# A change to a kernel

A Trainium2 kernel in raw Bass. Each change is traced through the code before it is run; then its result is given, and at the end why.

## The inputs

The reference program's inputs, by name, type and shape:

~~~text
L0_attn_hidden_states: float32 [32, 256, 128]
L0_attn_rel_pos: float32 [1]
L0_attn_Wq: float32 [128, 128]
L0_attn_Wk: float32 [128, 128]
L0_attn_Wv: float32 [128, 128]
L0_attn_Wo: float32 [128, 128]
L0_ffn_w_router: float32 [16, 128]
L0_ffn_gate_up_proj: float32 [16, 128, 512]
L0_ffn_down_proj: float32 [16, 256, 128]
L0_ffn_w_gate: float32 [256, 128]
L0_ffn_w_up: float32 [256, 128]
L0_ffn_w_down: float32 [128, 256]
L1_attn_Wq: float32 [128, 128]
L1_attn_bq: float32 [128]
L1_attn_Wk: float32 [128, 128]
L1_attn_bk: float32 [128]
L1_attn_Wv: float32 [128, 128]
L1_attn_bv: float32 [128]
L1_attn_Wo: float32 [128, 128]
L1_attn_bo: float32 [128]
L1_ffn_attention_mask: float32 [4, 1, 512, 512]
L1_ffn_position_ids: int32 [4, 512]
L1_ffn_router_w: float32 [128, 1]
L1_ffn_router_b: float32 [1]
L1_ffn_wq: float32 [128, 128]
L1_ffn_wk: float32 [128, 128]
L1_ffn_wv: float32 [128, 128]
L1_ffn_wo: float32 [128, 128]
L1_ffn_w1: float32 [128, 512]
L1_ffn_w2: float32 [512, 128]
L1_ffn_ln1: float32 [128]
L1_ffn_ln2: float32 [128]
~~~

## The kernel

This version passes the check below. Parts that the changes do not touch are left out, as marked.

~~~python
from contextlib import ExitStack
import numpy as np
import concourse.bass as bass
from concourse import mybir
F32 = mybir.dt.float32
BF16 = mybir.dt.bfloat16
I32 = mybir.dt.int32
U32 = mybir.dt.uint32
ALU = mybir.AluOpType
ACT = mybir.ActivationFunctionType
AX = mybir.AxisListType
P = 128
B, S, D = 32, 256, 128
TPS = S // P
NT = B * TPS
# ... lines 16 to 20 left out
NE = 16
# ... lines 22 to 25 left out
def after(engine, sem, count):
    if isinstance(count, int) and count <= 0:
# ... lines 28 to 32 left out
def pipeline(engine, steps, n, first):
# ... lines 34 to 37 left out
    for it in range(first):
        written(it)
    with engine.Fori(first // 2, n // 2) as k:
# ... lines 41 to 44 left out
    for it in range(n, n + 1 + max(lag for _, lag in steps)):
# ... lines 46 to 65 left out
def retention_phase(nc, w, keep):
    with Memory(nc) as m:
        x_sb, h2_all, h2T_all, logits_all = keep["x"], keep["h2"], keep["h2T"], keep["logits"]
        ident = keep["ident"]
# ... lines 70 to 155 left out
        FIRST_LOADS = ((ident, "ident"), (wq, "r_wq"), (wk, "r_wk"), (wv, "r_wv"), (q_scale, "q_scale"), (k_decay, "k_decay"))
# ... lines 157 to 161 left out
        def _(sp):
            for part, end in enumerate(X_PARTS):
                tiles = slice(TPS * X_PARTS[part - 1] if part else 0, TPS * end)
# ... lines 165 to 174 left out
        def _(pool):
# ... lines 176 to 190 left out
            def inv_std1(s, p, r):
                inv_std(s, p, mv1, stats1_done, ve1, minus_mean1, ve1_done, rstd1, rstd1_done, shift1, shift1_done, h_done)
                if isinstance(s, int) and s == 0:
# ... lines 194 to 197 left out
            def keep_h2(s, p, r):
                after(pool, h2_done, s + 1)
                if isinstance(s, int) and s == B - ZERO_TILES // TPS:
# ... lines 201 to 205 left out
            def decay_q(s, p, r):
                if isinstance(s, int) and s == 0:
# ... lines 208 to 216 left out
        def _(dve):
            def stats1_of(s, p, r):
                if isinstance(s, int) and s < FIRST:
                    for part, end in enumerate(X_PARTS):
                        if s == (X_PARTS[part - 1] if part else 0) or s == FIRST - 1 and end > FIRST:
# ... lines 222 to 231 left out
            def decayed_k(s, p, r):
                if isinstance(s, int) and s == 0:
# ... lines 234 to 242 left out
            def decay_scores(tile):
                def step(s, p, r):
                    if isinstance(s, int) and s == 0 and tile == 0:
# ... lines 246 to 272 left out
        def _(act):
            def prepare(s, p, r):
                if isinstance(s, int) and s == FIRST - 2:
# ... lines 276 to 293 left out
            def copy_qkv(s, p, r):
                if isinstance(s, int) and s == 0:
# ... lines 296 to 329 left out
        def _(pe):
            pe.wait_ge(loaded, LOADED)
            def transpose_h(s, p, r):
# ... lines 333 to 335 left out
                for t in range(TPS):
                    ins = nc.tensor.transpose(ps_turns[:, 0, t * P:(t + 1) * P], h[:, p, t], ident[:])
# ... lines 338 to 389 left out
            def transpose_h2(s, p, r):
# ... lines 391 to 393 left out
                for t in range(TPS):
                    ins = nc.tensor.transpose(ps_tail[:, t * P:(t + 1) * P], h2[:, p, t], ident[:])
# ... lines 396 to 405 left out
def constants():
# ... lines 407 to 416 left out
    return {"decay": f(decay), "q_decay": f(q_decay), "k_decay": f(k_decay), "own_head": f(own), "q_scale": f(q_scale),
            "ident": f(np.eye(P))}
# ... lines 419 to 428 left out
def mixture_phase(nc, w, keep):
    with Memory(nc) as m:
        x_sb, h2_all, h2T_all, logits = keep["x"], keep["h2"], keep["h2T"], keep["logits"]
        ident, w_up = keep["ident"], keep["expert_up"]
        sorted_in, y_rows, ids = keep["sorted_in"], keep["y_rows"], keep["ids"]
        before = m.sbuf("m_before", [P, P])
# ... lines 435 to 442 left out
        first = m.sbuf("m_first", [P, NT])
# ... lines 444 to 451 left out
        end = m.sbuf("m_end", [P, NE])
# ... lines 453 to 467 left out
        bank = [banks[:, i] for i in range(8)]
# ... lines 469 to 502 left out
        def _(sp):
            for to, name in ((before, "before"), (rank, "rank"), (tile_no, "tile_no"), (shared_up, "shared_up"),
                             (shared_down, "shared_down")):
                sp.dma_start(to[:], w[name]).then_inc(loaded, 16)
            sp.dma_start(w_down[:], w["ed"]).then_inc(down_loaded, 16)
            for name, to in keep["late"].items():
# ... lines 509 to 525 left out
            sp.wait_ge(late_loaded, 16 * len(keep["late"]))
        @block.gpsimd
        def _(pool):
# ... lines 529 to 548 left out
        def _(dve):
# ... lines 550 to 561 left out
            chained(nc.vector.tensor_reduce(first[:], work[:], AX.X, ALU.max))
            nc.vector.tensor_tensor(chosen[:], over_tiles(rank[:]), over_experts(first[:]),
# ... lines 564 to 575 left out
            chained(nc.vector.tensor_tensor_scan(end[:], ones[:, 0:NE], tiles[:], 0.0, ALU.mult, ALU.add))
            chained(nc.vector.tensor_tensor(base[:], end[:], tiles[:], ALU.subtract))
# ... lines 578 to 594 left out
            def find_experts(s, p, r):
                if not (isinstance(s, int) and s == 3):
                    return
                for half in range(2):
                    some = slice(half * NX // 2, (half + 1) * NX // 2)
                    reached = work[0:1, 0:NX // 2]
                    chained(nc.vector.tensor_tensor(reached, tile_no[:, some].unsqueeze(2).to_broadcast([1, NX // 2, NE]),
                                                    end[0:1].unsqueeze(1).to_broadcast([1, NX // 2, NE]), ALU.is_ge))
# ... lines 603 to 631 left out
        def _(act):
# ... lines 633 to 655 left out
        def _(pe):
# ... lines 657 to 672 left out
            def down(s, p, r):
                if isinstance(s, int) and s == 0:
# ... lines 675 to 686 left out
            def transpose_xe(t, p, r):
                after(pe, xe_loaded[p], 16 * (r + 1))
                after(pe, xeT_copied, t - 1)
                for j in range(PAIR):
                    ins = nc.tensor.transpose(bank[6 + p][:, j * P:(j + 1) * P], xe[:, p, j, 0:D], ident[:])
# ... lines 692 to 695 left out
            def read_experts(use, lag):
                def step(t, p, r):
                    turn = (p + lag) % 2
                    if turn == 0 or isinstance(t, int) and t == 0:
                        pairs = 2 - turn if not isinstance(t, int) else min(2 - turn, NX // PAIR - t)
                        _, values = nc.values_load_multi_w_load_instructions(
# ... lines 702 to 713 left out
            def transpose_hidden(t, p, r):
                after(pe, hidden_e_done, t + 1)
                after(pe, hiddenT_copied, t)
                for j in range(PAIR):
                    for f in range(EB):
                        ins = nc.tensor.transpose(bank[4][:, (j * EB + f) * P:(j * EB + f + 1) * P],
                                                  hidden_e[:, p, j, f * P:(f + 1) * P], ident[:])
# ... lines 721 to 744 left out
UNIT = 4
# ... lines 746 to 762 left out
def after_most(engine, sem, count, most):
    after(engine, sem, min(count, most) if isinstance(count, int) else count)
def attention_phase(nc, w, keep, out):
    with Memory(nc) as m:
        x_sb, given = keep["x"], keep["h2"]
        ident = keep["ident"]
        y_loaded = keep["y_loaded"]
        late = keep["late"]
        wq, wk, wv, wo = late["a_wq"], late["a_wk"], late["a_wv"], late["a_wo"]
        bq, bk, bv, bo, router = late["a_bq"], late["a_bk"], late["a_bv"], late["a_bo"], late["d_rw"]
# ... lines 773 to 790 left out
        part_dram = nc.dram_tensor("part_dram", (2, HALVES, SLOTS, AD, HH, S), BF16, kind="Internal").ap()
# ... lines 792 to 814 left out
        slots = [m.psum(f"a_slot{i}", [P, UNIT, S]) for i in range(3)]
# ... lines 816 to 872 left out
        def _(sp):
# ... lines 874 to 877 left out
            def store_parts(s, p, r):
                slots = lambda half, first, end: part_dram[p, half, first:end].rearrange("a d h s -> (d h) a s")
                rows = lambda half: part[half * HH * AD:(half + 1) * HH * AD, p].rearrange("r w a s -> r (w a) s")
                after(sp, part_step, 8 * s + 4)
                for half in range(HALVES):
                    after(sp, filled[p][half], twice(8 * FILLS, r))
                    sp.dma_start(slots(half, 2 * PARTS, SLOTS), rows(half)[:, PARTS:2 * PARTS - 1]
                                 ).then_inc(part_stored[p][half], 16)
                after(sp, part_step, 8 * (s + 1))
                for half in range(HALVES):
                    sp.dma_start(slots(half, 0, 2 * PARTS), rows(half)).then_inc(part_stored[p][half], 16)
# ... lines 889 to 922 left out
        def _(pool):
# ... lines 924 to 929 left out
            def add_given(s, p, r):
                if isinstance(s, int) and s < ROUNDS:
# ... lines 932 to 996 left out
        def _(dve):
# ... lines 998 to 1002 left out
            nc.vector.tensor_copy(ident_b[:], ident[:])
# ... lines 1004 to 1015 left out
            def maximum(j):
                half, t, g = j // 4, j % 4 // 2, j % 2
                def step(s, p, r):
# ... lines 1019 to 1021 left out
                    nc.vector.tensor_reduce(neg_max[:, p, half, t, g * UNIT:(g + 1) * UNIT], slots[SLOT_OF["m", j]][:],
# ... lines 1023 to 1037 left out
                after(dve, biased, s + 1)
                after(dve, y_done, s + 1)
                some = x_sb[:, bass.ds(s * TPS, TPS), :]
                nc.vector.tensor_tensor(some, some, ps_misc[:, 0:S].rearrange("p (t d) -> p t d", t=TPS), ALU.add
                                        ).then_inc(y_added, 1)
            def y_is_added(s, p, r):
                after(dve, y_added, s + 1)
            def stats3_of(s, p, r):
                for t in range(TPS):
                    nc.vector.bn_stats(stats3[:, p, t], x_sb[:, s * TPS + t, :]).then_inc(stats3_part, 1)
            def settle3(s, p, r):
                after(dve, stats3_part, TPS * (s + 1))
            def moments3(s, p, r):
                for t in range(TPS):
                    ins = nc.vector.bn_aggr(mv3[:, p, t], stats3[:, p, t])
                ins.then_inc(stats3_done, 1)
            def add_up(s, p, r):
                after(dve, product_done, s + 1)
                nc.vector.tensor_reduce(w_tok[:, bass.ds(s * TPS, TPS)], product[:, p], AX.X, ALU.add).then_inc(w_done, 1)
            pipeline(dve, [(maximum(0), 3), (add_y, 6), (given_added, 0), (maximum(1), 3), (y_is_added, 6),
                           (stats_of, 0), (maximum(2), 3), (settle, 0), (normalise(0), 5), (stats3_of, 6), (settle3, 6),
                           (maximum(3), 3), (moments3, 6), (moments, 0), (maximum(4), 3), (normalise(1), 5),
                           (maximum(5), 3), (add_up, 8), (maximum(6), 3), (maximum(7), 3)], B, ROUNDS)
        @block.scalar
        def _(act):
            act.wait_ge(preset_v, 3)
            nc.scalar.preload_act_table(ACT.Exp)
            def copy_hT(s, p, r):
                after(act, hT_done, s + 1)
                after(act, v_done, s - 1)
                nc.scalar.copy(hT[:, p], ps_misc[:, 0:S]).then_inc(hT_copied, 1)
            def copy_v(s, p, r):
                after(act, v_done, s + 1)
                after(act, v_padded, s - 1)
                nc.scalar.copy(v_tok[:, p], ps_misc[:, 0:S].rearrange("p (t d) -> p t d", t=TPS)).then_inc(v_copied, 1)
            def norm(s, p, r):
                after(act, shift_done, s + 1)
                after(act, hT_done, s - 1)
                for t in range(TPS):
                    ins = nc.scalar.activation(h[:, p, t], x_sb[:, s * TPS + t, :], ACT.Identity,
                                               bias=shift[:, p, t:t + 1], scale=rstd[:, p, t:t + 1])
                ins.then_inc(h_done, 1)
            def copy_qk(s, p, r):
                after(act, qk_done, s + 1)
                after(act, part_step, 8 * (s - 1))
                nc.scalar.activation(qk[:, p, 0], ps_misc[:, 0:S], ACT.Identity, bias=bq_scaled[:], scale=SCALE)
                nc.scalar.activation(qk[:, p, 1], ps_misc[:, S:], ACT.Identity, bias=bk[:]).then_inc(qk_copied, 1)
            def copy_maxT(half):
                def step(s, p, r):
                    after(act, maxT_done, HALVES * s + half + 1)
                    after(act, max_in[1 - p][half], 16 * (r + p))
                    nc.scalar.copy(max_T[:, half], ps_misc[:].bitcast(BF16)[0:PARTS * HH, 0:S]).then_inc(maxT_copied, 1)
                return step
            def exponential(j):
                def step(s, p, r):
                    after(act, e_filled, M_UNITS * s + j + 1)
                    after(act, o_done, AG * s + j // 2 - 1)
                    nc.scalar.activation(pT[:, j % PT_RING], slots[SLOT_OF["e", j]][:], ACT.Exp).then_inc(e_read, 1)
                return step
            def copy_o(half):
                def step(s, p, r):
                    after(act, o_done, AG * s + 2 * half + 2)
                    after(act, otok_done, TPS * s)
                    nc.scalar.copy(oT_pad[:, 2 * half:2 * half + 2], ps_o[:]).then_inc(o_copied, 1)
                return step
            def copy_oT(s, p, r):
                after(act, oT_done, s + 1)
                after(act, y_done, s - 1)
                nc.scalar.copy(oT[:, p], ps_misc[:, 0:S]).then_inc(oT_copied, 1)
            def norm3(s, p, r):
                after(act, shift3_done, s + 1)
                after(act, out_done, s - 1)
                for t in range(TPS):
                    ins = nc.scalar.activation(h3[:, p, t], x_sb[:, s * TPS + t, :], ACT.Identity,
                                               bias=shift3[:, p, t:t + 1], scale=rstd3[:, p, t:t + 1])
                ins.then_inc(h3_done, 1)
            e = [(exponential(j), 4) for j in range(M_UNITS)]
            pipeline(act, [e[0], e[1], (copy_maxT(1), 4), (copy_o(1), 5), (copy_hT, 1), e[2], e[3], (copy_qk, 1),
                           (norm3, 7), e[4], e[5], (copy_maxT(0), 3), (copy_o(0), 4), e[6], (copy_v, 1), (norm, 0),
                           e[7], (copy_oT, 5)], B, ROUNDS)
# ... lines 1118 to 1123 stand in the diff
                slot, at = SLOT_OF[kind, j], 2 * j + (kind == "e")
                s_m, s_e = (s, s - 1) if kind == "m" else (s + 1, s)
                back, unit = last_user("m", slot, at)
                after_most(pe, m_read, M_UNITS * (s_m - back) + unit + 1, ALL_M)
                back, unit = last_user("e", slot, at)
                after_most(pe, e_read, M_UNITS * (s_e - back) + unit + 1, ALL_E)
            def for_maximum(j):
                half, t, g = j // 4, j % 4 // 2, j % 2
                def step(s, p, r):
                    if j % 4 == 0:
                        after(pe, filled[p][half], 16 * FILLS * (r + 1))
                    free_slot("m", j, s)
                    for q in range(UNIT):
                        head = g * UNIT + q
                        ins = nc.tensor.matmul(slots[SLOT_OF["m", j]][:, q],
                                               q_stack[0:QK_ROWS, p, half, head, t * P:(t + 1) * P],
                                               k_stack[0:QK_ROWS, p, half, head], start=True, stop=True)
                    ins.then_inc(m_filled, 1)
                return step
            def for_exponential(j):
                half, g, t = j // 4, j % 4 // 2, j % 2
                def step(s, p, r):
                    if j % 4 == 0:
                        after(pe, max_in[p][half], 16 * (r + 1))
                    free_slot("e", j, s)
                    for q in range(UNIT):
                        head = g * UNIT + q
                        ins = nc.tensor.matmul(slots[SLOT_OF["e", j]][:, q],
                                               k_stack[0:EXP_ROWS, p, half, head, t * P:(t + 1) * P],
                                               q_stack[0:EXP_ROWS, p, half, head], start=True, stop=True)
                    ins.then_inc(e_filled, 1)
                return step
            def values(g):
                def step(s, p, r):
                    if g == 0:
                        after(pe, v_padded, s + 1)
                    if g % 2 == 0:
                        after(pe, o_copied, HALVES * s + g // 2)
                    after(pe, e_read, M_UNITS * s + 2 * g + 2)
                    for t in range(TPS):
                        for q in range(UNIT):
                            ins = nc.tensor.matmul(ps_o[q * APAD:(q + 1) * APAD, g % 2], v_pad[:, p, t, g * UNIT + q],
                                                   pT[:, (2 * g + t) % PT_RING, q], start=t == 0, stop=t == TPS - 1,
                                                   skip_group_check=True)
                    ins.then_inc(o_done, 1)
                return step
            TURNS = (("y", 6, y_added, 1, 0), ("max1", 4, maxT_copied, 2, 1), ("hT", 1, hT_copied, 1, 0),
                     ("token0", 5, otok_copied, 2, 0), ("qk", 1, qk_copied, 1, 0),
                     ("token1", 5, otok_copied, 2, 1), ("max0", 3, maxT_copied, 2, 0), ("v", 1, v_copied, 1, 0),
                     ("oT", 5, oT_copied, 1, 0))
            def misc_free(name, s):
                at = [turn[0] for turn in TURNS].index(name)
                lag = TURNS[at][1]
                for n, (_, other_lag, read, per, which) in enumerate(TURNS):
                    if isinstance(s, int) or n == (at - 1) % len(TURNS):
                        other = s + lag - other_lag - (1 if n >= at else 0)
                        if isinstance(s, int):
                            if other < 0:
                                continue
                            other = min(other, B - 1)
                        after(pe, read, per * other + which + 1)
            def transpose_h(s, p, r):
                after(pe, h_done, s + 1)
                misc_free("hT", s)
                for t in range(TPS):
                    ins = nc.tensor.transpose(ps_misc[:, t * P:(t + 1) * P], h[:, p, t], ident[:])
                ins.then_inc(hT_done, 1)
            def transpose_max(half):
                def step(s, p, r):
                    after(pe, max_step, 8 * s + 4 * half + 4)
                    misc_free(f"max{half}", s)
                    for t in range(TPS):
                        ins = nc.tensor.transpose(ps_misc[:].bitcast(BF16)[0:PARTS * HH, t * P:(t + 1) * P],
                                                  max_part[:, half, t].rearrange("p a h -> p (a h)"), ident_b[:])
                    ins.then_inc(maxT_done, 1)
                return step
            def by_token(t):
                def step(s, p, r):
                    if t == 0:
                        after(pe, o_copied, HALVES * (s + 1))
                    misc_free(f"token{t}", s)
                    for g in range(AG):
                        ins = nc.tensor.transpose(ps_misc[:, g * P:(g + 1) * P], oT_pad[:, g, t * P:(t + 1) * P],
                                                  ident[:])
# ... lines 1208 to 1213 stand in the diff
                nc.tensor.matmul(ps_misc[:, S:], wk[:], hT[:, p], start=True, stop=True).then_inc(qk_done, 1)
            def project_v(s, p, r):
                misc_free("v", s)
                for t in range(TPS):
                    ins = nc.tensor.matmul(ps_misc[:, t * D:(t + 1) * D], hT[:, p, t * P:(t + 1) * P], wv[:],
                                           start=True, stop=True)
                ins.then_inc(v_done, 1)
            def transpose_o(s, p, r):
                after(pe, otok_copied, TPS * (s + 1))
                misc_free("oT", s)
                for t in range(TPS):
                    ins = nc.tensor.transpose(ps_misc[:, t * P:(t + 1) * P],
                                              o_tok[:, p, t].rearrange("p h e -> p (h e)"), ident[:])
                ins.then_inc(oT_done, 1)
            def output(s, p, r):
                after(pe, oT_copied, s + 1)
                misc_free("y", s)
                for t in range(TPS):
                    ins = nc.tensor.matmul(ps_misc[:, t * D:(t + 1) * D], oT[:, p, t * P:(t + 1) * P], wo[:],
                                           start=True, stop=True)
                ins.then_inc(y_done, 1)
            M = [(for_maximum(j), 3) for j in range(M_UNITS)]
            E = [(for_exponential(j), 4) for j in range(M_UNITS)]
            pipeline(pe, [M[0], (output, 6), E[0], M[1], E[1], (transpose_max(1), 4), (values(3), 5), M[2],
                           (transpose_h, 1), E[2], (by_token(0), 5), M[3], E[3], (project_qk, 1), (values(0), 4), M[4],
                           E[4], (by_token(1), 5), M[5], E[5], (values(1), 4), (transpose_max(0), 3), M[6], E[6],
                           (project_v, 1), M[7], E[7], (transpose_o, 5), (values(2), 4)], B, ROUNDS)
def by_half(weight):
    return np.ascontiguousarray(weight.reshape(-1, HALVES, HH, AD).transpose(0, 1, 3, 2).reshape(-1, D))
SEL = S // 8
GB = P // SEL
G = B // GB
HG = 4
SPREADS = 4
FF = 512
FB = FF // P
LATE = {"a_wq": [P, D], "a_wk": [P, D], "a_wv": [P, D], "a_wo": [P, D], "a_bq": [P, 1], "a_bk": [P, 1], "a_bv": [P, D],
        "a_bo": [P, D], "d_rw": [P, D], "d_rb": [P, 1], "d_wqkv": [P, 3 * D], "d_wo": [P, AG, D],
        "d_ln1": [P, 1], "d_ln2": [P, 1], "d_own_head": [P, AH], "d_pick": [B, GB, G],
        "d_row": [P, G], "d_row_ids": [P, G], "d_real": [P, 1], "d_inv": [P, AD // 2], "d_column": [P, TPS]}
IDS = 4
RMS_EPS = 1e-6
TWO_PI = 2 * np.pi
C1 = 6.28125
C2 = float(np.float32(np.round((TWO_PI - C1) * 2.0 ** 21) / 2.0 ** 21))
C3 = float(TWO_PI - C1 - C2)
ROUND = 1.5 * 2.0 ** 23
def routed_phase(nc, w, keep, out):
    with Memory(nc) as m:
        work, w_tok = keep["h2"], keep["w_tok"]
        ident = keep["ident"]
        t = keep["late"]
        w1 = m.sbuf("d_w1", [P, FF])
        w2 = m.sbuf("d_w2", [P, FB, D])
        half_pow = m.sbuf("d_half_pow", [P, G])
        ones = m.sbuf("d_ones", [B, P])
        w_row = m.sbuf("d_w_row", [B, S])
        top = m.sbuf("d_top", [B, SEL])
        top_u = m.sbuf("d_top_u", [B, SEL], U32)
        top_i = m.sbuf("d_top_i", [B, SEL])
        coef_row = m.sbuf("d_coef_row", [B, SEL])
        spread_i = m.sbuf("d_spread_i", [B, B, SEL])
        row_f = m.sbuf("d_row_f", [P, G])
        rows = m.sbuf("d_rows", [P, G], I32)
        row_ids_f = m.sbuf("d_row_ids_f", [P, G])
        rows_ids = m.sbuf("d_rows_ids", [P, G], I32)
        w_sel = m.sbuf("d_w_sel", [P, G])
        coef = m.sbuf("d_coef", [P, G])
        one_hot = m.sbuf("d_one_hot", [P, TPS, B * SEL])
        flat = work[:].rearrange("p t w -> p (t w)")[:, 0:NT * D]
        half_flat = NT * D // 2
        prob = flat[:, 0:half_flat].rearrange("p (g h j) -> p g h j", g=G, h=AH)
        mask_rows = flat[:, half_flat:half_flat + G * S].rearrange("p (g s) -> p g s", g=G)
        mask_T = flat[:, half_flat + G * S:].rearrange("p (g c i) -> p g c i", g=G, c=TPS)
        hidden = flat[:, half_flat:].rearrange("p (f n) -> p f n", f=FB)
        mask = m.sbuf("d_mask", [P, G, SEL])
        pos = m.sbuf("d_pos", [P, G], I32)
        pos_f = m.sbuf("d_pos_f", [P, G])
        angle = m.sbuf("d_angle", [P, G, AD // 2])
        turns = m.sbuf("d_turns", [P, G, AD // 2])
# ... lines 1294 to 1315 left out
        ps = m.psum("d_ps", [P, G, 512])
# ... lines 1317 to 1338 left out
        qkv_done = m.sem("d_qkv_done")
        v_copied = m.sem("d_v_copied")
# ... lines 1341 to 1347 left out
        top_score_done = m.sem("d_top_score_done")
# ... lines 1349 to 1364 left out
        halves = [slice(half * HG, (half + 1) * HG) for half in range(2)]
        K = SEL - 1
        def subtract_max(engine, half):
            some = prob[:, halves[half], :, 0:K]
            return engine.tensor_tensor(some, some, top_score[:, halves[half]].unsqueeze(3).to_broadcast([P, HG, AH, K]),
                                        ALU.subtract)
        def normalise(engine, half):
            some = prob[:, halves[half], :, 0:K]
            return engine.tensor_tensor(some, some, total[:, halves[half]].unsqueeze(3).to_broadcast([P, HG, AH, K]),
# ... lines 1374 to 1386 left out
        def _(sp):
# ... lines 1388 to 1391 left out
        def _(pool):
# ... lines 1393 to 1412 left out
            pool.wait_ge(top_score_done, 1)
# ... lines 1414 to 1417 left out
            for g in range(G):
                pool.wait_ge(result_done, g // HG + 1)
                nc.gpsimd.indirect_dma_start(out, index(rows, g), square[:, g], None).then_inc(scattered, 16)
        @block.vector
        def _(dve):
# ... lines 1423 to 1429 left out
            chained(v.tensor_scalar(w_row[:], ps[0:B, 0, 0:S], t["d_rb"][0:B], None, ALU.add))
# ... lines 1431 to 1439 left out
            v.tensor_tensor(spread_i[:], top_i[:].unsqueeze(1).to_broadcast([B, B, SEL]),
                            ident[0:B, 0:B].unsqueeze(2).to_broadcast([B, B, SEL]), ALU.mult).then_inc(top_done, 1)
            dve.wait_ge(picked, 1)
            v.tensor_tensor(row_f[:], ps[:, 3, 0:G], t["d_row"][:], ALU.add)
            chained(v.tensor_tensor(row_ids_f[:], ps[:, 3, 0:G], t["d_row_ids"][:], ALU.add))
            v.tensor_copy(rows[:], row_f[:])
            v.tensor_copy(rows_ids[:], row_ids_f[:]).then_inc(picked_read, 1)
            v.tensor_scalar(w_sel[:], ps[:, 3, G:2 * G], t["d_real"][:], None, ALU.mult)
            v.tensor_copy(coef[:], ps[:, 3, 2 * G:3 * G])
            dve.wait_ge(picked, 2)
            for c in range(TPS):
                ins = v.tensor_scalar(one_hot[:, c].rearrange("p (a n) -> p a n", a=2), ps[:, 1:3],
# ... lines 1452 to 1492 left out
            for half in range(2):
                gs = slice(half * HG, (half + 1) * HG)
                dve.wait_ge(qkv_done, (half + 1) * HG)
                dve.wait_ge(v_copied, (half + 1) * HG)
                value = ps[:, gs, 0:2 * D].rearrange("p g (h e) -> p g h e", e=AD)
                v.tensor_tensor(qk[:, gs], value,
                                cos[:, gs].rearrange("p g u f -> p g (u f)").unsqueeze(2).to_broadcast([P, HG, 2 * AH, AD]),
                                ALU.mult)
                F = AD // 2
                for u in range(2):
                    ins = v.tensor_tensor(swapped[:, gs, :, u * F:(u + 1) * F], value[:, :, :, (1 - u) * F:(2 - u) * F],
                                          sin[:, gs, u].unsqueeze(2).to_broadcast([P, HG, 2 * AH, F]), ALU.mult)
# ... lines 1505 to 1510 left out
            for half, gs in enumerate(halves):
                dve.wait_ge(score_done, (half + 1) * HG)
                chained(v.tensor_tensor(prob[:, gs, :, 0:K],
                                        ps[:, gs].rearrange("p g (h j) -> p g h j", h=AH)[:, :, :, 0:K],
                                        mask[:, gs, 0:K].unsqueeze(2).to_broadcast([P, HG, AH, K]), ALU.add))
                v.tensor_reduce(top_score[:, gs], prob[:, gs, :, 0:K], AX.X, ALU.max).then_inc(top_score_done, 1)
            dve.wait_ge(top_score_done, 2)
            subtract_max(v, 1).then_inc(less_max_dve, 1)
            for half, gs in enumerate(halves):
                dve.wait_ge(exp_done, half + 1)
                chained(v.tensor_reduce(total[:, gs], prob[:, gs, :, 0:K], AX.X, ALU.add))
                if half == 0:
                    chained(v.reciprocal(total[:, gs], total[:, gs]))
                    chained(normalise(v, half))
                else:
                    v.reciprocal(total[:, gs], total[:, gs]).then_inc(total_done, 1)
            dve.wait_ge(preset, 4)
            for half, gs in enumerate(halves):
                for g in range(half * HG, (half + 1) * HG):
                    if half == 1 and g == HG:
                        dve.wait_ge(normed, 1)
                    after(dve, oT_done, g - 1)
                    for b in range(GB):
                        rows_b = slice(b * SEL, (b + 1) * SEL)
                        ins = v.transpose(probT[rows_b, g % 2, :, rows_b], prob[rows_b, g])
                    ins.then_inc(probT_done, 1)
            dve.wait_ge(y_done, G)
            x1 = xn
            v.tensor_tensor(x1[:], h_sel[:], ps[:, :, 0:D], ALU.add).then_inc(x1_done, 1)
            dve.wait_ge(x1_done, 1)
            mean_square(x1)
            chained(v.tensor_tensor(h_sel[:], h_sel[:], by_token(coef), ALU.mult))
            chained(v.tensor_tensor(x_sel[:], x_sel[:], h_sel[:], ALU.add))
            dve.wait_ge(rstd_done, 3)
            v.tensor_tensor(square[:], x1[:], by_token(rstd), ALU.mult).then_inc(xn_done, 1)
            for gs in halves:
                dve.wait_ge(down_done, gs.stop)
                chained(v.tensor_tensor(xn[:, gs], x1[:, gs], ps[:, gs, 0:D], ALU.add))
                chained(v.tensor_tensor(xn[:, gs], xn[:, gs], w_sel[:, gs].unsqueeze(2).to_broadcast([P, HG, D]), ALU.mult))
                v.tensor_tensor(square[:, gs], xn[:, gs], x_sel[:, gs], ALU.add).then_inc(result_done, 1)
        @block.scalar
        def _(act):
            for g in range(G):
                act.wait_ge(xnT_done, g + 1)
                nc.scalar.activation(xnT[:, g], ps[:, g, 0:P], ACT.Copy, scale=t["d_ln1"][:]).then_inc(xnT_copied, 1)
            act.wait_ge(preset, 4)
            for g in range(G):
                act.wait_ge(qkv_done, g + 1)
                nc.scalar.copy(v_pad[:, g, :, 0:AD], ps[:, g, 2 * D:3 * D].rearrange("p (h e) -> p h e", h=AH)
                               ).then_inc(v_copied, 1)
            act.wait_ge(angle_done, 1)
            for u in range(2):
                nc.scalar.activation(cos[:, :, u], angle_c[:], ACT.Sin)
            nc.scalar.activation(sin[:, :, 0], angle[:], ACT.Sin, scale=-1.0)
            nc.scalar.activation(sin[:, :, 1], angle[:], ACT.Sin).then_inc(rope_ready, 1)
            for g in range(G):
                act.wait_ge(qkT_done, g + 1)
                nc.scalar.mul(qT[:, g], ps[:, g, 0:P], AD ** -0.5)
                nc.scalar.copy(kT[:, g], ps[:, g, P:2 * P]).then_inc(qkT_copied, 1)
            for g in range(G):
                act.wait_ge(maskT_done, g + 1)
                nc.scalar.copy(mask_T[:, g].rearrange("p c i -> p (c i)"), ps[:, g, 0:S]).then_inc(maskT_copied, 1)
            for g in range(G):
                act.wait_ge(mask_done, g + 1)
                nc.scalar.copy(mask[:, g], ps[:, g, 0:SEL]).then_inc(mask_read, 1)
            for half in range(2):
                act.wait_ge(less_max_dve if half else less_max, 1)
                some = prob[:, half * HG:(half + 1) * HG, :, 0:SEL - 1]
                nc.scalar.activation(some, some, ACT.Exp).then_inc(exp_done, 1)
            for g in range(G):
                act.wait_ge(oT_done, g + 1)
                after(act, y_done, g - 1)
                nc.scalar.copy(oT[:, g % 2].rearrange("p a i -> p (a i)"), ps[:, g]).then_inc(oT_copied, 1)
            for g in range(G):
                act.wait_ge(xnT_done, G + g + 1)
                nc.scalar.activation(xnT[:, g], ps[:, g, 0:P], ACT.Copy, scale=t["d_ln2"][:]).then_inc(xnT_copied, 1)
            for u in range(2 * FB):
                act.wait_ge(up_done, u + 1)
                half, f = u // FB, u % FB
                nc.scalar.activation(hidden[:, f, half * 512:(half + 1) * 512], ps[:, u], ACT.Gelu_apprx_tanh
# ... lines 1591 to 1600 stand in the diff
                for b in range(GB):
                    ins = nc.tensor.matmul(ps[b * SEL:(b + 1) * SEL, 3, n * G:(n + 1) * G], row[:], t["d_pick"][:, b],
                                           start=True, stop=True)
            ins.then_inc(picked, 1)
            pe.wait_ge(top_done, 2)
            for half in range(2):
# ... lines 1607 to 1612 stand in the diff
                for g in range(G):
                    nc.tensor.transpose(ps[:, g, 0:P], xn[:, g], ident[:]).then_inc(xnT_done, 1)
            transpose_xn(0, xn)
            for g in range(G):
# ... lines 1617 to 1622 stand in the diff
                                              qk[:, g, which * AH:(which + 1) * AH].rearrange("p h e -> p (h e)"), ident[:])
                ins.then_inc(qkT_done, 1)
            pe.wait_ge(clamped, 1)
            for g in range(G):
                pe.wait_ge(qkT_copied, g + 1)
                for c in range(TPS):
                    ins = nc.tensor.transpose(ps[:, g, c * P:(c + 1) * P], mask_rows[:, g, c * P:(c + 1) * P], ident[:])
                ins.then_inc(maskT_done, 1)
            for g in range(G):
                pe.wait_ge(maskT_copied, g + 1)
                for b in range(GB):
                    rows_b = slice(b * SEL, (b + 1) * SEL)
                    for c in range(TPS):
                        ins = nc.tensor.matmul(ps[rows_b, g, 0:SEL], mask_T[:, g, c, rows_b],
                                               one_hot[:, c, (g * GB + b) * SEL:(g * GB + b + 1) * SEL],
                                               start=c == 0, stop=c == TPS - 1)
                ins.then_inc(mask_done, 1)
            for g in range(G):
                pe.wait_ge(mask_read, g + 1)
                pe.wait_ge(*spread_ready(g))
                for b in range(GB):
                    rows_b = slice(b * SEL, (b + 1) * SEL)
                    ins = nc.tensor.matmul(ps[rows_b, g], qT[:, g, rows_b], k_spread[:, g % SPREADS, b], start=True, stop=True)
                ins.then_inc(score_done, 1)
            def transpose_and_output(g):
                pe.wait_ge(oT_copied, g + 1)
# ... lines 1649 to 1654 stand in the diff
                    a, q = head // 4, head % 4
                    ins = nc.tensor.matmul(ps[q * APAD:(q + 1) * APAD, g, a * P:(a + 1) * P], v_pad[:, g, head],
                                           probT[:, g % 2, head], start=True, stop=True, skip_group_check=True)
                ins.then_inc(oT_done, 1)
                if g > 0:
# ... lines 1660 to 1665 stand in the diff
                half, f = u // FB, u % FB
                pe.wait_ge(xnT_copied, G + (half + 1) * HG)
                nc.tensor.matmul(ps[:, u], w1[:, f * P:(f + 1) * P], xnT[:, half * HG:(half + 1) * HG],
                                 start=True, stop=True).then_inc(up_done, 1)
            for g in range(G):
                pe.wait_ge(gelu_done, FB * (g // HG + 1))
                for f in range(FB):
                    ins = nc.tensor.matmul(ps[:, g, 0:D], hidden[:, f, g * P:(g + 1) * P], w2[:, f],
                                           start=f == 0, stop=f == FB - 1)
                ins.then_inc(down_done, 1)
def constants4():
    f = lambda a: np.ascontiguousarray(a, dtype=np.float32)
    p, g = np.arange(P), np.arange(G)
    b = g[None, :] * GB + p[:, None] // SEL
    return {"d_own_head": f(p[:, None] // AD == np.arange(AH)), "d_row": f(b * S), "d_row_ids": f(np.minimum(b, IDS - 1) * S),
            "d_pick": f(np.arange(B)[:, None, None] == g[None, None, :] * GB + np.arange(GB)[None, :, None]),
            "d_real": f((p % SEL != SEL - 1)[:, None]), "d_column": f(p[:, None] + P * np.arange(TPS)),
            "d_inv": f(np.broadcast_to(1.0 / np.float32(10000.0) ** (np.arange(0, AD, 2, dtype=np.float32) / AD),
                                       (P, AD // 2)))}
def two_layers(nc, w, out):
    with Memory(nc) as m:
        internal = lambda name, rows, width: nc.dram_tensor(name, (rows, width), F32, kind="Internal").ap()
        keep = {"x": m.sbuf("x", [P, NT, D]), "h2": m.sbuf("h2", [P, NT, W]), "ident": m.sbuf("ident", [P, P]),
                "w_tok": m.sbuf("w_tok", [P, NT]), "y_loaded": [m.sem(f"y_loaded{n}") for n in range(len(Y_LOADS))],
                "x_rows": internal("x_rows", NT * P, D), "sorted_in": internal("sorted_in", NX * P, W),
                "y_rows": internal("y_rows", (NX + NT) * P, D)}
        keep["late"] = {name: m.sbuf(name, shape) for name, shape in LATE.items()}
        with Memory(nc) as early:
            keep.update(h2T=early.sbuf("h2T", [P, B * S]), ids=early.sbuf("ids", [P, NX + NT]), logits=early.sbuf("logits", [P, NT, NE]),
                        expert_up=early.sbuf("expert_up", [P, NE, 2 * EF]))
            retention_phase(nc, w, keep)
            mixture_phase(nc, w, keep)
        attention_phase(nc, w, keep, out)
        routed_phase(nc, w, keep, out)
def layouts(inputs):
    a0 = {k[8:]: v for k, v in inputs.items() if k.startswith("L0_attn_")}
    f0 = {k[7:]: v for k, v in inputs.items() if k.startswith("L0_ffn_")}
    a1 = {k[8:]: v for k, v in inputs.items() if k.startswith("L1_attn_")}
    f1 = {k[7:]: v for k, v in inputs.items() if k.startswith("L1_ffn_")}
    on_all = lambda v: np.broadcast_to(v[None], (P,) + v.shape)
    w = {**constants(), **constants2(), **constants4(),
         "x": a0["hidden_states"].reshape(NT, P, D).transpose(1, 0, 2),
         "r_wq": a0["Wq"], "r_wk": a0["Wk"], "r_wv": a0["Wv"], "r_wo": a0["Wo"],
         "router": f0["w_router"].T, "eu": f0["gate_up_proj"].transpose(1, 0, 2),
         "ed": f0["down_proj"].reshape(NE, EB, P, D).transpose(2, 0, 1, 3),
         "shared_up": np.stack([f0["w_gate"].T, f0["w_up"].T], 1).reshape(P, 2, EB, P),
         "shared_down": f0["w_down"].T.reshape(EB, P, D).transpose(1, 0, 2),
         "a_wq": by_half(a1["Wq"].T), "a_wk": by_half(a1["Wk"].T), "a_wv": a1["Wv"].T, "a_wo": a1["Wo"].T,
         "a_bq": by_half(a1["bq"][None]).T, "a_bk": by_half(a1["bk"][None]).T,
         "a_bv": on_all(a1["bv"]).T, "a_bo": on_all(a1["bo"]),
         "d_rw": on_all(f1["router_w"][:, 0]), "d_rb": on_all(f1["router_b"]),
         "d_wqkv": np.concatenate([f1["wq"], f1["wk"], f1["wv"]], 1), "d_wo": pad_heads(f1["wo"], AD),
         "d_w1": f1["w1"], "d_w2": f1["w2"].reshape(FB, P, D).transpose(1, 0, 2),
         "d_ln1": f1["ln1"][:, None], "d_ln2": f1["ln2"][:, None],
         "d_position": f1["position_ids"][:, :S].reshape(IDS * S, 1),
         "d_mask": f1["attention_mask"][:, 0, :S, :S].reshape(IDS * S, S)}
    return {name: np.ascontiguousarray(a) for name, a in w.items()}
def kernel(**inputs):
    import concourse.bacc as _bacc
    from concourse.bass_utils import run_bass_kernel_spmd as _run
    nc = _bacc.Bacc("TRN2", target_bir_lowering=False, num_devices=1)
    arrays, w = {}, {}
    for name, a in layouts({k: np.asarray(v) for k, v in inputs.items()}).items():
        arrays[f"in_{name}_dram"] = a
        w[name] = nc.dram_tensor(f"in_{name}_dram", a.shape, mybir.dt.from_np(a.dtype), kind="ExternalInput").ap()
    out = nc.dram_tensor("out_0_dram", (NT * P, D), F32, kind="ExternalOutput").ap()
    two_layers(nc, w, out)
    r = _run(nc, [arrays], core_ids=[0])
    return np.asarray(r.results[0]["out_0_dram"]).reshape(B, S, D)
~~~

## The check

Each version is built for the chip and then run in the instruction-level simulator with its race detector on. The run must end, and the outputs must be finite and agree with the reference within bounds. A version can fail by a data race, a semaphore race, a deadlock, NaN or inf, wrong values, a read of memory that it has not written, or a refusal by the build. The simulator fills memory that was never written with NaN and refuses most reads of bytes that still belong to an earlier tile.

## Change 1, to the kernel above

~~~diff
--- before.py
+++ after.py
@@ -1118,6 +1118,10 @@
         @block.tensor
         def _(pe):
             nc.tensor.matmul(ps_misc[:, 0:D], bv[:], wo[:], start=True, stop=True).then_inc(bias_sum, 1)
+            def keep_warm(times):
+                for _ in range(times):
+                    nc.tensor.matmul(slots[2][:, 0], ident[:], late["d_wqkv"][:, 0:S], start=True, stop=True)
+            keep_warm(14)
             pe.wait_ge(preset_v, 3)
             pe.wait_ge(ones_in, 16 * 2 * HALVES)
             def free_slot(kind, j, s):
@@ -1208,6 +1212,8 @@
                     ins.then_inc(otok_done, 1)
                 return step
             def project_qk(s, p, r):
+                if isinstance(s, int) and s < 2:
+                    keep_warm(8)
                 after(pe, hT_copied, s + 1)
                 misc_free("qk", s)
                 nc.tensor.matmul(ps_misc[:, 0:S], wq[:], hT[:, p], start=True, stop=True)
@@ -1591,10 +1597,14 @@
                                      ).then_inc(gelu_done, 1)
         @block.tensor
         def _(pe):
+            def keep_warm(times, g, first, end):
+                for _ in range(times):
+                    nc.tensor.matmul(ps[:, g, first:end], ident[:], t["d_wqkv"][:, 0:end - first], start=True, stop=True)
             for c in range(TPS):
                 ins = nc.tensor.transpose(ps[0:B, 0, c * P:(c + 1) * P], w_tok[:].rearrange("p (b c) -> p b c", c=TPS)[:, :, c],
                                           ident[:])
             ins.then_inc(wT_done, 1)
+            keep_warm(6, G - 1, 0, 3 * D)
             pe.wait_ge(top_done, 1)
             pe.wait_ge(preset, 2)
             for n, row in enumerate((top_i, top, coef_row)):
@@ -1607,6 +1617,7 @@
                 ins = nc.tensor.matmul(ps[:, 1 + half], ones[:],
                                        spread_i[:, half * B // 2:(half + 1) * B // 2], start=True, stop=True)
             ins.then_inc(picked, 1)
+            keep_warm(38, G - 1, 0, 3 * D)
             pe.wait_ge(picked_read, 2)
             def transpose_xn(n, xn):
                 pe.wait_ge(xn_done, n + 1)
@@ -1617,6 +1628,8 @@
                 pe.wait_ge(xnT_copied, g + 1)
                 nc.tensor.matmul(ps[:, g, 0:3 * D], xnT[:, g], t["d_wqkv"][:], start=True, stop=True).then_inc(qkv_done, 1)
             for g in range(G):
+                if g % HG == 0:
+                    keep_warm(16, G - 1, 3 * D, 512)
                 pe.wait_ge(roped, g // HG + 1)
                 for which in range(2):
                     ins = nc.tensor.transpose(ps[:, g, which * P:(which + 1) * P],
@@ -1649,6 +1662,8 @@
                 for a in range(AG):
                     ins = nc.tensor.matmul(ps[:, g, 0:D], oT[:, g % 2, a], t["d_wo"][:, a], start=a == 0, stop=a == AG - 1)
                 ins.then_inc(y_done, 1)
+            pe.wait_ge(top_score_done, 1)
+            keep_warm(16, HG - 1, 0, 3 * D)
             for g in range(G):
                 pe.wait_ge(probT_done, g + 1)
                 for head in range(AH):
@@ -1660,6 +1675,7 @@
                     transpose_and_output(g - 1)
             transpose_and_output(G - 1)
             pe.wait_ge(x1_done, 1)
+            keep_warm(10, 0, D, 512)
             transpose_xn(1, square)
             pe.wait_ge(loaded, 2 * 16)
             for u in range(2 * FB):
~~~

### Trace

1. The hunks in order.
- Attention PE, start: `keep_warm(14)` writes `slots[2][:, 0]` from `ident` and `late["d_wqkv"][:, 0:S]`.
- `project_qk`: `keep_warm(8)` for integer s < 2, same bytes.
- Routed PE, start: a new helper writes `ps[:, g, first:end]`. The first call is 6 matmuls on bank 7, columns 0:384.
- After `picked`: 38 matmuls, bank 7, columns 0:384.
- In the `roped` loop at g = 0 and g = 4: 16 matmuls, bank 7, columns 384:512.
- Before the `probT_done` loop: `wait_ge(top_score_done, 1)`, then 16 matmuls, bank 3, columns 0:384.
- After `x1_done`: 10 matmuls, bank 0, columns 128:512.
No semaphore increment is added.

2. Operand legality. B = 32, SEL = 32, GB = 4, G = 8, HG = 4. `ps` is [128, 8, 512] F32, so one g is 2 KiB, one bank. `ident` is [128, 128], and `d_wqkv` is [128, 384] in `LATE`. The moving widths are 256, 384, 128 and 384 (512 - 128), all within 384 and within a bank. Attention's `slots[2]` is [128, 4, 256] F32, 4 KiB, and `[:, 0]` is 1 KiB inside one bank. Every operand is legal.

3. Is `d_wqkv` written before attention reads it? The mixture SP queue loads every entry of `keep["late"]` and ends on `sp.wait_ge(late_loaded, 16 * len(keep["late"]))`. The bias matmul just above the new call reads `bv` and `wo`, which come from the same loop under the same wait. The crossing between phases is in unprinted lines, but `d_wqkv` has the same standing as those two operands. `ident` comes from the first phase.

4. Attention, `keep_warm(14)`: does anything read `slots[2]` yet? Its readers are `maximum` on DVE, after PE fills, and `exponential` on ACT after `e_filled`. In `pipeline(pe, ...)`, M has lag 3 and E has lag 4, so the first fill is at trip 3. The warm matmuls come earlier on the PE queue, and the Trainium skill's tensor page says matmuls start and complete in program order. The later fills use `start=True`, so no warm value survives.

5. `project_qk` has lag 1: s = 0 runs at trip 1 and s = 1 at trip 2. Both precede the first M at trip 3. A middle trip has a loop variable for s and a final trip has s near 31, so neither warms. For trips 1 and 2 no reader of `slots[2]` has been released. `ps_misc` is a separate PSUM tensor and is not touched. Closed by the lag of 3 on M[0].

6. Routed, `keep_warm(6, 7, 0, 384)`. DVE is then reading `ps[0:B, 0, 0:S]`, bank 0; the pick matmuls go to bank 3 and the spread to banks 1 and 2. Bank 7 has no printed reader before the xn transposes. The same holds for the 38 matmuls: DVE reads bank 3 (`row_f`, `w_sel`, `coef`) and `ps[:, 1:3]`. `transpose_xn(0, xn)` overwrites bank 7 columns 0:128 later on the same queue. DVE lines 1452 to 1492 are left out; the printed ones show no conflict.

7. The `roped` loop at g = 0. Just before it, PE issues for g = 7 `nc.tensor.matmul(ps[:, g, 0:3 * D], ...).then_inc(qkv_done, 1)`, taking `qkv_done` to 8. The next PE instructions are the 16 warm matmuls on `ps[:, 7, 384:512]`, with no wait between. What does `qkv_done` = 8 release? ACT: `act.wait_ge(qkv_done, g + 1)`, then `nc.scalar.copy(v_pad[:, g, :, 0:AD], ps[:, g, 2 * D:3 * D]...)`. At g = 7 this reads bank 7, columns 256:384, on all 128 partitions. Does any wait order the two? PE's next wait, `pe.wait_ge(roped, g // HG + 1)`, stands after the warm matmuls. ACT waits only on `qkv_done`, which the matmul before them raised. Nothing orders them.

8. Do disjoint columns save it? The bytes do not overlap: 384:512 against 256:384. The Trainium skill's PSUM page says that a TensorE write and a ScalarE or VectorE access to one bank and quadrant at once is a `PSUM_COLLISION`, even at disjoint columns, and that guarding goes by bank and quadrant. Both accesses cover all four quadrants of bank 7.

9. The DVE side at the same place. For half = 1, DVE waits `qkv_done` 8 and `v_copied` 8, then reads `value = ps[:, gs, 0:2 * D]` with gs = 4:8, which includes bank 7. `roped` reaches 2 only after that half. The warm group at g = 4 is issued after `roped` 1 and before `wait_ge(roped, 2)`. So these 16 writes can meet the DVE reads of half 1, `qk[:, gs]` and the two `swapped` products, again with no ordering. DVE does not need v for these products, yet it waits on `v_copied`: that wait keeps ACT and DVE reads off one bank, so the kernel depends on the bank rule elsewhere.

10. Can the timing hide it? ACT's g = 7 copy becomes ready as the warm burst begins, and the burst is 16 matmuls of 128 columns. The second burst starts after DVE turns to half 1, behind the transposes of g = 0 to 3. Both windows are wide on an ordinary schedule.

11. Remaining places. `wait_ge(top_score_done, 1)`: DVE raises it after half 0's chained add of `ps[:, gs]`, gs = 0:4, so bank 3 has been read; half 1 reads banks 4 to 7. Bank 3 is next written by the oT matmuls for g = 3 on PE. No deadlock: of `score_done` DVE needs only 4, which PE raised before. This burst is properly guarded.

12. `keep_warm(10, 0, 128, 512)` follows `x1_done`, raised by the add that reads `ps[:, :, 0:D]`. Its next reader is ACT after `xnT_done` 9, behind the burst on PE. Safe.

13. Weighing. No value is corrupted in bytes, no wait is unmeetable and no memory goes unwritten. The fault is the unordered access to PSUM bank 7: PE warm writes at columns 384:512 against ACT's `v_pad` copy at g = 7, then against DVE's rope reads of half 1. It is met first in the routed phase at g = 0. The forecast is a PSUM bank conflict reported as a data race; the remaining doubt is whether the check counts disjoint columns of one bank.

Verdict before the run: it fails with a data race (chance of passing: 12 in 100).

### Result

The version failed with a data race.

~~~text
PsumBankConflict: PSUM bank conflict (core 0): Activation READ(d_ps) and the earlier PE WRITE(d_ps) both use PSUM bank 7, partitions 0-31, and nothing orders them: the earlier instruction is PE instruction #5881 and engine Activation is only synchronized with PE instructions through #5871.
Prior Instruction I-10465 :  PE Matmult out=[dt.float32@d_ps_set+3968:[[4096, 128], [1, 128]]] in=[dt.float32@d_wqkv_set:[[384, 128], [1, 128]], dt.float32@ident_set:[[128, 128], [1, 128]]] start_tensor_calc=True stop_tensor_calc=True tile_size=(128, 128) tile_position=(0, 0) 
Current Instruction I-10245 : ACT TensorCopy wait:S[d_qkv_done]>=8 out=[dt.float32@d_v_pad_set+3584:[[4096, 128], [32, 16], [1, 8]]] in=[dt.float32@d_ps_set+3840:[[4096, 128], [1, 128]]]  update:S[d_v_copied]++1
~~~

## Trying a fix

Step 7 found it: I-10465 writes column 384 of bank 7 (3968 = 7·512 + 384), while I-10245, released by `d_qkv_done` 8, reads from 256 (3840). Each burst must precede the increment releasing its bank's next reader, and follow the previous reader; both `roped` bursts need moving.

~~~diff
--- before.py
+++ after.py
@@ -1627,9 +1627,11 @@
             for g in range(G):
                 pe.wait_ge(xnT_copied, g + 1)
+                if g == G - 1:
+                    keep_warm(16, G - 1, 3 * D, 512)
                 nc.tensor.matmul(ps[:, g, 0:3 * D], xnT[:, g], t["d_wqkv"][:], start=True, stop=True).then_inc(qkv_done, 1)
             for g in range(G):
-                if g % HG == 0:
-                    keep_warm(16, G - 1, 3 * D, 512)
                 pe.wait_ge(roped, g // HG + 1)
+                if g == HG - 1:
+                    keep_warm(16, HG - 1, 3 * D, 512)
                 for which in range(2):
                     ins = nc.tensor.transpose(ps[:, g, which * P:(which + 1) * P],
~~~

The first burst now follows `xnT_copied` 8, so ACT has left bank 7, and precedes the matmul raising `qkv_done` to 8. The second follows `roped` 1 on bank 3 and precedes `qkT_done` 4, like the transposes beside it. No count changes and no wait is added, so no deadlock arises. The later bursts on banks 3 and 0 have not been reached by the run; steps 11 and 12 support them, leaving a small doubt. Chance of passing: 91 in 100.

The patched version passed the check.

The run confirms both new places under the race detector; the patched version was not run on a chip. The patch cures the fault and keeps all 32 filler matmuls of the two bursts, but no longer directly before the waits for `roped` 1 and `roped` 2: the first 16 stand before the g = 7 projection and hold back `qkv_done` 8. The second 16 rest on the left-out line that raises `roped`, which likely follows DVE's reads of banks 0 to 3.

## Why change 1 failed

The rule is the one the Trainium skill's PSUM page gives: accesses are guarded by bank and quadrant, so spare columns are not spare room while another engine reads the bank.

Before the change, the next PE write to bank 7 after the projection was the g = 7 transposes, behind `roped` 2; its increment is left out, and likely follows the reads of half 1.

A run on a chip would be harmed when the two accesses overlap: the same page measures an error status and mostly wrong data for the reader.

The trace in hindsight. Step 7 decided it, and step 8 supplied the bank rule; both hold. Step 13 is false in "No value is corrupted in bytes": the PSUM page measures wrong data in colliding reads even at disjoint columns. The result settles step 13's doubt whether disjoint columns count.

Step 9's conflict with DVE's reads of half 1 is likely but named by no message; the patched version removes it by moving that burst to bank 3, ahead of the g = 3 transposes. Steps 3 to 6 and 9 leaned partly on left-out lines (the phase crossing, the body of `pipeline`, DVE lines, the `roped` increment). The bursts found safe in steps 4 to 6, 11 and 12 stay unchanged in the patched version, which passed.

To carry over. When filler matmuls are added to a PSUM bank's spare columns, check every ScalarE and VectorE access to that bank and quadrant, read or write, whichever earlier increment releases it, and require an order between those accesses and the filler: a wait for them before it, or the filler ahead of the increment that releases them.
